# A change to a kernel

A Trainium2 kernel in raw Bass. Each change is traced through the code before it is run; then its result is given, and at the end why.

## The inputs

The reference program's inputs, by name, type and shape:

~~~text
x: float32 [128, 128, 256]
adj: float32 [128, 128, 128]
L0_gnn_W_t: float32 [256, 256]
L0_gnn_b_t: float32 [256]
L0_gnn_W_h: float32 [256, 256]
L0_gnn_theta: float32 [256, 256]
L1_gnn_w_se: float32 [3, 256]
L1_gnn_b_se: float32 [3]
L1_gnn_conv1_w: float32 [256, 256, 1]
L1_gnn_bn1_g: float32 [256]
L1_gnn_bn1_b: float32 [256]
L1_gnn_bn1_m: float32 [256]
L1_gnn_bn1_v: float32 [256]
L1_gnn_conv2_w: float32 [256, 256, 17]
L1_gnn_bn2_g: float32 [256]
L1_gnn_bn2_b: float32 [256]
L1_gnn_bn2_m: float32 [256]
L1_gnn_bn2_v: float32 [256]
L1_gnn_w_msg: float32 [256, 256]
L1_gnn_b_msg: float32 [256]
L1_gnn_w_ih: float32 [768, 512]
L1_gnn_b_ih: float32 [768]
L1_gnn_w_hh: float32 [768, 256]
L1_gnn_b_hh: float32 [768]
~~~

## The kernel

This version passes the check below. Parts that the changes do not touch are left out, as marked.

~~~python
from contextlib import ExitStack
import numpy as np
import concourse.bass as bass
from concourse import mybir
F32 = mybir.dt.float32
F32R = mybir.dt.float32r
ALU = mybir.AluOpType
ACT = mybir.ActivationFunctionType
P = 128
D = 256
KD = D // P
EPS = 1e-5
TAPS = 17
L = P + TAPS // 2
SLOTS = L // 2
REST = (L - P) // 2
CW = 64
CHUNKS = D // CW
def reached(eng, sem, count):
    if isinstance(count, int) and count <= 0:
        return
    eng.wait_ge(sem, count)
def pipeline(eng, units, stages, step, peeled=0, unroll=2):
    first = max(stages, peeled)
    first += -first % unroll
    for i in range(first):
        step(i, i % unroll, i // unroll, lambda s, i=i: 0 <= i - s < units)
    with eng.Fori(first // unroll, units // unroll) as block:
        for u in range(unroll):
# ... lines 30 to 36 stand in the diff
    RING = 4
    PIECES = 4
# ... lines 39 to 49 stand in the diff
        bt_raw = sb("bt_raw", [P, D])
        bt_hr = sb("bt_hr", [P, D], F32R)
        bt_h = sb("bt_h", [P, D])
        bt_l = sb("bt_l", [P, D])
        bt_rows = sb("bt_rows", [P, 2, D], F32R)
        ones0 = sb("ones0", [P, P])
# ... lines 56 to 61 stand in the diff
        xh = sb("xh", [P, 2, KD, 2 * P], F32R)
        xl = sb("xl", [P, 2, KD, 2 * P], F32R)
        ah = sb("ah", [P, 2, 2, P], F32R)
        al = sb("al", [P, 2, 2, P], F32R)
        fh = sb("fh", [P, 2, 2, D], F32R)
        fl = sb("fl", [P, 2, 2, D], F32R)
# ... lines 68 to 80 left out
        neg_half = sb("neg_half", [P, 4])
# ... lines 82 to 85 left out
        dw = sb("dw", [ROWS, GW], F32R)
        tr = sb("tr", [P, TC])
# ... lines 88 to 99 stand in the diff
        s_wl = sem("weights_low")
        s_in = [sem(f"x_adj_loaded{b}") for b in range(RING)]
        s_xn = [sem(f"x_nodes_loaded{b}") for b in range(RING)]
# ... lines 103 to 130 left out
        s_tr = sem("taps_loaded")
        s_th = sem("taps_high")
        s_tl = sem("taps_low")
        s_ts = sem("taps_stored")
# ... lines 135 to 145 stand in the diff
            sp.dma_start(bt_raw[:, :], b_t.partition_broadcast(P)).then_inc(s_w, 16)
            sp.dma_start(mk[:, :], masks).then_inc(s_w, 16)
            sp.dma_start(dw_raw[:, :], dft_w).then_inc(s_w, 16)
# ... lines 149 to 197 stand in the diff
            nc.scalar.activation(w_hi[:, :, :], w_raw[:, :, :], ACT.Copy).then_inc(s_wh, 1)
            nc.scalar.activation(bt_hr[:, :], bt_raw[:, :], ACT.Copy).then_inc(s_wh, 1)
            nc.scalar.activation(dw_hi[:, :], dw_raw[:, :], ACT.Copy).then_inc(s_wh, 1)
            act.wait_ge(s_k, 3)
            nc.scalar.activation(ones[:, :], ones0[:, :], ACT.Copy).then_inc(s_wh, 1)
# ... lines 203 to 208 stand in the diff
                        reached(act, s_hom, p2 - 1)
# ... lines 210 to 223 stand in the diff
                    reached(act, s_ex, p)
                    nc.scalar.activation(below[:, :, :], mix[:, u], ACT.Relu, scale=-1.0).then_inc(s_below, 1)
                    reached(act, s_below, p + 1)
                    reached(act, s_res, p)
                    nc.scalar.activation(ex[:, :, :], below[:, :, :], ACT.Exp, scale=-1.0).then_inc(s_ex, 1)
                if live(1):
                    p = i - 1
                    r = (n - 1) % RING
# ... lines 232 to 239 stand in the diff
                    reached(act, s_hom, p - 1)
# ... lines 241 to 250 stand in the diff
                if live(2):
# ... lines 252 to 259 stand in the diff
                    reached(act, s_out[v], (p - v) * 8)
                    nc.scalar.activation(x1t[:, v], ps_t[:, :, :], ACT.Copy).then_inc(s_x1t, 1)
# ... lines 262 to 270 stand in the diff
            nc.gpsimd.memset(ident[:, :], 0.0).then_inc(s_k, 1)
            nc.gpsimd.memset(neg_half[:, :], -0.5).then_inc(s_k, 1)
            nc.gpsimd.memset(eps[:, :], EPS).then_inc(s_k, 1)
            pool.wait_ge(s_k, 4)
            nc.gpsimd.affine_select(out=ident[:, :], in_=ident[:, :], compare_op=ALU.not_equal, fill=1.0,
                                    base=0, pattern=[[-1, P]], channel_multiplier=1).then_inc(s_k, 1)
# ... lines 277 to 282 stand in the diff
                        reached(pool, s_diff, i - 3)
# ... lines 284 to 294 left out
                if live(4):
# ... lines 296 to 299 left out
                    nc.gpsimd.tensor_tensor(res[:, u], ex[:, :, :], xn[:, n % RING], ALU.add).then_inc(s_res, 1)
                if live(1):
                    p = i - 1
# ... lines 303 to 309 stand in the diff
            dve.wait_ge(s_wh, 3)
            nc.vector.tensor_tensor(w_lo[:, :, :], w_raw[:, :, :], w_hi[:, :, :].bitcast(F32), ALU.subtract).then_inc(s_wl, 1)
            nc.vector.scalar_tensor_tensor(dw[:, :], dw_hi[:, :].bitcast(F32), mk[0:ROWS, 3:4], dw_raw[:, :],
                                           ALU.mult, ALU.add).then_inc(s_wl, 1)
            nc.vector.tensor_tensor(bt_l[:, :], bt_raw[:, :], bt_hr[:, :].bitcast(F32), ALU.subtract).then_inc(s_wl, 1)
            nc.vector.tensor_scalar(bt_h[:, :], bt_hr[:, :].bitcast(F32), mk[:, 0:1], None, ALU.mult).then_inc(s_wl, 1)
            dve.wait_ge(s_wl, 4)
            for b in range(2):
                nc.vector.scalar_tensor_tensor(bt_rows[:, b], bt_l[:, :], mk[:, 1:2], bt_h[:, :], ALU.mult, ALU.add).then_inc(s_wl, 1)
# ... lines 319 to 325 stand in the diff
                    nc.vector.tensor_scalar(sums_eps[:, u, 0:2], ps_deg[:, :, 0], 1e-6, None, ALU.add).then_inc(s_dege, 1)
                if live(5):
                    reached(dve, s_x1, p5 - 1)
                    reached(dve, s_res, p5 + 1)
                    nc.vector.scalar_tensor_tensor(y[:, v], mix[:, v], 0.0, res[:, v], ALU.max, ALU.add).then_inc(s_y, 1)
# ... lines 331 to 368 left out
                if live(2):
                    reached(dve, s_het, p2 + 1)
                    reached(dve, s_hom, p2 - 1)
                    for b in range(2):
# ... lines 373 to 384 stand in the diff
            pe.wait_ge(s_wh, 4)
            pe.wait_ge(s_k, 5)
# ... lines 387 to 398 stand in the diff
                    if b == 0:
# ... lines 400 to 408 stand in the diff
                    reached(pe, s_x1t, i - 7)
                    for b in range(2):
                        nc.tensor.matmul(ps_deg[:, b], al[:, u, b], ones[:, 0:2], start=True, stop=False)
# ... lines 412 to 433 stand in the diff
                    reached(pe, s_x1t, p)
                    reached(pe, s_dege, p2 + 1 if live(2) else pairs)
                    for b in range(2):
                        for c in range(KD):
                            last = nc.tensor.transpose(ps_t[:, c, b * P:b * P + P], x1[:, v, b, c * P:c * P + P], ident[:, :])
                    last.then_inc(s_xp, 1)
                if live(2):
# ... lines 441 to 485 stand in the diff
        hh = sb("hh", [P, 2, B, D], F32R)
        hl = sb("hl", [P, 2, B, D], F32R)
# ... lines 488 to 500 stand in the diff
        s_c1 = sem("conv1_done")
# ... lines 502 to 505 left out
        s_xs = sem("spectrum_summed")
# ... lines 507 to 529 stand in the diff
                    reached(pool, s_xh, p + 1)
                    reached(pool, s_c1, p - 1)
                    nc.gpsimd.tensor_tensor(xl[:, (u - 1) % 2], x[:, r], xh[:, (u - 1) % 2].bitcast(F32), ALU.subtract).then_inc(s_xl, 1)
# ... lines 533 to 546 stand in the diff
                    for b in range(B):
                        reached(act, s_f, B * p + b + 1)
                        reached(act, s_xs, B * (p - 1) + b + 1)
                        nc.scalar.activation(rest[:, b], ps_f[:, b, :, L:2 * L], ACT.Copy).then_inc(s_fr, 1)
                if live(1):
                    p, r = i - 1, (u - 1) % RING
                    at_block = k if r <= u else k - 1
                    reached(act, s_x[r], (at_block + 1) * 16)
                    reached(act, s_c1, p - 1)
                    nc.scalar.activation(xh[:, (u - 1) % 2], x[:, r], ACT.Copy).then_inc(s_xh, 1)
                if live(2):
                    p, r = i - 2, (u - 2) % RING
                    reached(act, s_c1, p + 1)
                    reached(act, s_f, B * (p - 1))
                    nc.scalar.activation(hh[:, u % 2], ps_c[:, r], ACT.Relu).then_inc(s_hh, 1)
# ... lines 562 to 597 stand in the diff
                                                ps_f[:, b, :, 0:L], rest[:, b], ALU.add).then_inc(s_xs, 1)
                if live(2):
                    p, r = i - 2, (u - 2) % RING
                    reached(dve, s_hh, p + 1)
                    reached(dve, s_f, B * (p - 1))
                    nc.vector.scalar_tensor_tensor(hl[:, u % 2], ps_c[:, r], 0.0, hh[:, u % 2].bitcast(F32), ALU.max, ALU.subtract).then_inc(s_hl, 1)
# ... lines 604 to 620 stand in the diff
                        passes = [q for c in range(KD) for q in ((xl, w_h, c), (xh, w_l, c), (xh, w_h, c))]
                        for t, (xx, ww, c) in enumerate(passes):
                            last = nc.tensor.matmul(ps_c[:, r, b], xx[:, v, c, nodes], ww[:, c], start=False,
                                                    stop=(b == B - 1 and t == len(passes) - 1))
                    last.then_inc(s_c1, 1)
                if live(3):
                    p, v = i - 3, (u - 3) % 2
                    reached(pe, s_hl, p + 1)
                    for b in range(B):
                        reached(pe, s_xs, B * (p - 1) + b + 1)
                        for c in range(KD):
                            nc.tensor.matmul(ps_f[:, b, c, 0:2 * L], hh[:, v, b, c * P:c * P + P], f.rearrange("p s d -> p (s d)"), start=True, stop=False)
# ... lines 633 to 656 stand in the diff
        s_yc = sem("products_copied")
# ... lines 658 to 663 left out
        STAGES = 4
        UNROLL = BUFS * SPLIT
        assert REST == BUFS
        def place(s):
            return x_spec[:, :, bass.ds(s, 1)].rearrange("p c o r g -> p c (o r g)")
        def is_rest(s):
            return isinstance(s, int) and s < REST
# ... lines 671 to 681 stand in the diff
                        reached(sp, s_yl, s + 1)
                        for part, rows in enumerate((yh, yl)):
                            sp.dma_start(y_rest[part, :, 2 * s:2 * s + 2], rows[:, s % 2].bitcast(F32)).then_inc(s_rest[s % 2], 16)
                    else:
                        reached(sp, s_ys, s)
                        sp.dma_start(y_spec[bass.ds(2 * s - 2 * REST, 2)].rearrange("d g c -> g d c"), place(s)).then_inc(s_out, 16)
# ... lines 688 to 745 left out
            def step(i, u, k, live):
                if live(2):
                    s, b, v = i - 2, (u - 2) % BUFS, (u - 2) % SPLIT
                    reached(pe, s_wl, s + 1)
                    if isinstance(s, int) and s == BUFS:
                        pe.wait_ge(s_yc, 1)
                    reached(pe, s_ys, s - BUFS)
                    re, im, both = slice(0, 1), slice(1, 2), slice(0, 2)
                    if isinstance(s, int) and s == 0:
                        three_passes(ps[:, b, 0, re], 0, v, re, True, True)
                        three_passes(ps[:, b, 0, im], 1, v, im, True, True).then_inc(s_m, 1)
                    else:
                        three_passes(ps[:, b, 0], 0, v, both, True, False)
                        three_passes(ps[:, b, 0, im], 1, v, re, False, True)
                        three_passes(ps[:, b, 1, re], 1, v, im, True, True).then_inc(s_m, 1)
            pipeline(pe, SLOTS, STAGES, step, unroll=UNROLL)
def phase_c(nc, G, x1_t, y_spec, y_rest, dft_i, dft_r, bn2, masks, adj_t, w_ih, w_hh, w_ms, b_ih, b_hh, b_msg, b_se, form, y_n):
    B = 4
    T = B * P
# ... lines 765 to 768 left out
    with ExitStack() as ctx:
        def sb(name, shape, dt=F32):
            return ctx.enter_context(nc.sbuf_tensor("c_" + name, shape, dt))
        def sem(name):
            return ctx.enter_context(nc.semaphore("c_" + name))
# ... lines 774 to 790 left out
        ident = sb("ident", [P, P])
        neg_half = sb("neg_half", [P, B])
# ... lines 793 to 798 left out
        bn = sb("bn", [P, 4, KD])
# ... lines 800 to 804 left out
        mk = sb("mk", [P, 5])
        yf = sb("yf", [P, 2, B, D])
        yr = sb("yr", [RR, 2, D], F32R)
        yh = sb("yh", [P, B, D], F32R)
        yl = sb("yl", [P, B, D], F32R)
# ... lines 810 to 825 left out
        aa = sb("aa", [P, B, P])
# ... lines 827 to 830 left out
        tr, rr, hn, npre, nn, tz, xa, nb = (work[:, n] for n in range(8))
# ... lines 832 to 837 left out
        shift = sb("shift", [P, B])
# ... lines 839 to 845 left out
        s_w = sem("message_weights_loaded")
        s_wg = [sem("w_hh_loaded"), sem("w_ih_loaded")]
        s_b = sem("biases_loaded")
        s_wh = sem("weights_high")
        s_wl = sem("weights_low")
        s_c = sem("constants")
# ... lines 852 to 870 left out
        s_ch = sem("xconv_high")
        s_cl = sem("xconv_low")
# ... lines 873 to 893 left out
        s_tr = sem("r_tanh")
# ... lines 895 to 911 left out
        ah, al = ahl[:, :, 0], ahl[:, :, 1]
# ... lines 913 to 957 left out
        def _(act):
# ... lines 959 to 976 left out
            def step(i, u, k, live):
# ... lines 978 to 990 left out
                if live(4):
# ... lines 992 to 994 left out
                    for b in range(B):
                        nc.scalar.activation(yo[:, b], ps_y[:, b], ACT.Identity, bias=shift[:, b:b + 1],
                                             scale=rstd[:, b:b + 1]).then_inc(s_yo, 1)
# ... lines 998 to 1062 left out
            def step(i, u, k, live):
                if live(4):
                    go = i - 4
                    reached(pool, s_ve, go + 1)
                    reached(pool, s_yo, B * go)
                    nc.gpsimd.tensor_tensor(rstd[:, :], var_eps[:, :], neg_half[:, :], ALU.pow).then_inc(s_rstd, 1)
# ... lines 1069 to 1242 left out
        def _(pe):
# ... lines 1244 to 1250 left out
            def gate(bank, v, which, j, own, inputs, sums_of=None, ahead_of_last=None):
                cols = slice(which * D + j * P, which * D + j * P + P)
                out = ps_g[:, bank, :]
                terms = []
# ... lines 1255 to 1365 left out
def masks():
# ... lines 1367 to 1377 left out
def transforms():
    nodes = spectrum(np.arange(P))
    taps = spectrum(TAPS // 2 - np.arange(TAPS))
# ... lines 1381 to 1383 left out
    back = 2.0 / L * spectrum(np.arange(P)).T
# ... lines 1385 to 1390 left out
def kernel(**inputs):
# ... lines 1392 to 1395 left out
    G = x.shape[0]
# ... lines 1397 to 1400 left out
    def bn(layer):
        return vector(np.concatenate([a[f"L1_gnn_bn{layer}_{v}"] for v in "gbmv"]), 4)
    nodes, taps, back, over = transforms()
# ... lines 1404 to 1409 left out
        "w_c1": tiles(a["L1_gnn_conv1_w"][:, :, 0]),
# ... lines 1411 to 1432 left out
    x1_t = nc.dram_tensor("x1_t", (P, KD, G * P), F32, kind="Internal").ap()
    taps_s = nc.dram_tensor("taps_s", (16, 3, 2 * TAPS * 2048), F32, kind="Internal").ap()
    w_spec = nc.dram_tensor("w_spec", (KD * CHUNKS, P, L, CW), F32, kind="Internal").ap()
# ... lines 1436 to 1446 stand in the diff
    return r.results[0]["out_y"].reshape(P, G, D).transpose(1, 0, 2)
~~~

## The check

Each version is built for the chip and then run in the instruction-level simulator with its race detector on. The run must end, and the outputs must be finite and agree with the reference within bounds. A version can fail by a data race, a semaphore race, a deadlock, NaN or inf, wrong values, a read of memory that it has not written, or a refusal by the build. The simulator fills memory that was never written with NaN and refuses most reads of bytes that still belong to an earlier tile.

## Change 1, to the kernel above

~~~diff
--- before.py
+++ after.py
@@ -30,7 +30,18 @@
             step(block * unroll + u, u, block, lambda s: True)
     for i in range(units - units % unroll, units + stages - 1):
         step(i, i % unroll, i // unroll, lambda s, i=i: 0 <= i - s < units)
-def phase_a(nc, G, x_n, x_t, adj_t, w0, b_t, masks, x1_t, taps, taps_s, dft_w, w_spec):
+def written_out(units, stages, step, unroll, lead=0):
+    for i in range(-lead, units + stages - 1):
+        step(i, i % unroll, i // unroll, lambda s, i=i: 0 <= i - s < units)
+def kept(keep):
+    half = KD * D
+    w_h = keep[:, 0:half].rearrange("p (c o) -> p c o", c=KD).bitcast(F32R)
+    w_l = keep[:, half:2 * half].rearrange("p (c o) -> p c o", c=KD).bitcast(F32R)
+    shift_rows = keep[:, 2 * half:3 * half].rearrange("p (b d) -> p b d", b=2).bitcast(F32R)
+    f = keep[:, 3 * half:3 * half + 2 * L].rearrange("p (s l) -> p s l", s=2).bitcast(F32R)
+    ones = keep[:, 3 * half + 2 * L:3 * half + 2 * L + P].bitcast(F32R)
+    return w_h, w_l, shift_rows, f, ones
+def phase_a(nc, G, x_n, x_t, adj_t, w0, b_t, masks, x1_t, taps, taps_s, dft_w, w_spec, w_c1, bn1, dft_f, keep, s_spec):
     pairs = G // 2
     ROWS = 3 * 2 * TAPS
     GW = 2 * L
@@ -39,11 +50,13 @@
     PL = L // PIECES
     TB = 4
     TC = 2 * TAPS * TB * 4 * P // P
+    LEAD = TB
     with ExitStack() as ctx:
         def sb(name, shape, dt=F32):
             return ctx.enter_context(nc.sbuf_tensor("a_" + name, shape, dt))
         def sem(name):
             return ctx.enter_context(nc.semaphore("a_" + name))
+        spec = sb("spec", [P, 2, L, CW])
         w_raw = sb("w_raw", [P, KD, 3 * D])
         w_hi = sb("w_hi", [P, KD, 3 * D], F32R)
         w_lo = sb("w_lo", [P, KD, 3 * D], F32R)
@@ -56,6 +69,20 @@
         ones = sb("ones", [P, P], F32R)
         ident = sb("ident", [P, P])
         mk = sb("mk", [P, 5])
+        c_raw = sb("c_raw", [P, KD, D])
+        c_scaled = sb("c_scaled", [P, KD, D])
+        bn = sb("bn", [P, 4, KD])
+        ve = sb("ve", [P, KD])
+        rs = sb("rs", [P, KD])
+        scale = sb("scale", [P, KD])
+        mscale = sb("mscale", [P, KD])
+        shift = sb("shift", [P, KD])
+        diag = sb("diag", [P, 2, KD, P])
+        shift_h = sb("shift_h", [P, D], F32R)
+        shift_l = sb("shift_l", [P, D])
+        shift_m = sb("shift_m", [P, D])
+        f_raw = sb("f_raw", [P, L])
+        c_h, c_l, shift_rows, f, ones_kept = kept(keep)
         xt = sb("xt", [P, RING, KD, 2 * P])
         at = sb("at", [P, RING, 2, P])
         xn = sb("xn", [P, RING, 2, D])
@@ -88,12 +115,12 @@
         th = sb("th", [P, TC], F32R)
         tl = sb("tl", [P, TC], F32R)
         gs = sb("gs", [ROWS, RING, 4, P], F32R)
-        spec = sb("spec", [P, 2, L, CW])
         ps_hh = ctx.enter_context(nc.psum_tensor("a_ps_hh", [P, 4, 2 * D], F32))
         ps_g = ctx.enter_context(nc.psum_tensor("a_ps_g", [P, 2, D], F32))
         ps_hom = ctx.enter_context(nc.psum_tensor("a_ps_hom", [P, 2, D], F32))
         ps_t = ctx.enter_context(nc.psum_tensor("a_ps_t", [P, KD, 2 * P], F32))
         ps_w = ctx.enter_context(nc.psum_tensor("a_ps_w", [P, 2 * D], F32))
+        ps_scale, ps_shift = ps_w[:, 0:D], ps_w[:, D:2 * D]
         ps_deg = ps_t[:, 0, 0:4].rearrange("p (b two) -> p b two", b=2)
         s_w = sem("weights_loaded")
         s_wh = sem("weights_high")
@@ -135,11 +162,18 @@
         s_gs = [sem(f"taps_stacked{b}") for b in range(RING)]
         s_gm = sem("spectra_made")
         s_gw = sem("spectra_copied")
-        s_spec = [sem("spectra_stored0"), sem("spectra_stored1")]
+        s_cw = sem("spectrum_weights_loaded")
+        s_cn = sem("normalisation_steps")
+        s_rs = sem("normalisation_rsqrt")
+        s_bc = sem("normalisation_on_all_partitions")
+        s_ch = sem("spectrum_weights_high")
+        s_cl = sem("spectrum_weights_low")
         block = ctx.enter_context(nc.Block())
         STAGES = 8
         UNROLL = 16
         assert pairs == KD * (D // 8) and UNROLL * 8 == 2 * CW
+        def taps_live(i):
+            return lambda s: 0 <= i + LEAD - s < pairs
         @block.sync
         def _(sp):
             sp.dma_start(w_raw[:, :, :], w0).then_inc(s_w, 16)
@@ -149,49 +183,55 @@
             def step(i, n, k, live):
                 u = n % 2
                 v = 1 - u
+                t, tn, tk = i + LEAD, (i + LEAD) % UNROLL, (i + LEAD) // UNROLL
+                ahead = taps_live(i)
                 if live(0):
                     r = n % RING
                     reached(sp, s_xl, i - RING + 1)
                     reached(sp, s_al, i - RING + 1)
                     sp.dma_start(xt[:, r], x_t[:, :, bass.ts(i, 2 * P)]).then_inc(s_in[r], 16)
                     sp.dma_start(at[:, r], adj_t[:, bass.ts(i, 2 * P)].rearrange("p (b m) -> p b m", b=2)).then_inc(s_in[r], 16)
-                    if n % TB == 0:
-                        m = k * (UNROLL // TB) + n // TB
-                        here = taps[bass.ds(m, 1)]
-                        reached(sp, s_tl, m)
-                        sp.dma_start(tr[:, :], here.rearrange("o p c -> (o p) c")).then_inc(s_tr, 16)
+                if ahead(0) and tn % TB == 0:
+                    m = t // TB
+                    here = taps[bass.ds(m, 1)]
+                    reached(sp, s_tl, m)
+                    sp.dma_start(tr[:, :], here.rearrange("o p c -> (o p) c")).then_inc(s_tr, 16)
                 if live(4):
                     p = i - 4
                     reached(sp, s_res, p - RING + 1)
                     sp.dma_start(xn[:, n % RING], x_n[:, bass.ts(p, 2 * D)].rearrange("p (b d) -> p b d", b=2)).then_inc(s_xn[n % RING], 16)
-                    if n % TB == 0:
-                        m = k * (UNROLL // TB) + n // TB - 1
-                        here = taps_s[bass.ds(m, 1)]
-                        reached(sp, s_tl, m + 1)
-                        for copy, part in enumerate((th, tl, th)):
-                            sp.dma_start(here[:, copy].rearrange("o (p c) -> (o p) c", p=P), part[:, :].bitcast(F32)).then_inc(s_ts, 16)
-                if live(6):
-                    q, r = i - 6, (n - 6) % RING
-                    m, at_step = k * (UNROLL // TB) + (n - 6) // TB, (n - 6) % TB
+                if ahead(4) and tn % TB == 0:
+                    m = t // TB - 1
                     here = taps_s[bass.ds(m, 1)]
+                    reached(sp, s_tl, m + 1)
+                    for copy, part in enumerate((th, tl, th)):
+                        sp.dma_start(here[:, copy].rearrange("o (p c) -> (o p) c", p=P), part[:, :].bitcast(F32)).then_inc(s_ts, 16)
+                if ahead(6):
+                    q, r = t - 6, (t - 6) % RING
+                    m, at_step = (t - 6) // TB, (t - 6) % TB
+                    here = taps_s[bass.ds(m, 1)]
+                    reached(sp, s_gm, 4 * (q - RING + 1))
                     reached(sp, s_ts, 48 * (m + 1))
                     sp.dma_start(gs[:, r].rearrange("p c k -> p (c k)").bitcast(F32),
                                  here.rearrange("o h (r x c) -> (o h r) x c", x=TB, c=4 * P)[:, at_step]).then_inc(s_gs[r], 16)
-                piece = n % 8 - 1
-                if 0 <= piece < PIECES and live(10 + piece):
-                    q = i - 10 - piece
-                    half = (n - 10 - piece) % 16 // 8
+                piece = tn % 8 - 1
+                if 0 <= piece < PIECES and ahead(10 + piece):
+                    q = t - 10 - piece
+                    half = q % 16 // 8
                     reached(sp, s_gw, 4 * (q + 1))
-                    sp.dma_start(w_spec[bass.ds(2 * k - 2 + half, 1), :, piece * PL:piece * PL + PL].rearrange("o p d c -> (o p) d c"),
+                    sp.dma_start(w_spec[bass.ds(2 * tk - 2 + half, 1), :, piece * PL:piece * PL + PL].rearrange("o p d c -> (o p) d c"),
                                  spec[:, half, piece * PL:piece * PL + PL]).then_inc(s_spec[half], 16)
+                if i == pairs - 8:
+                    sp.dma_start(bn[:, :, :], bn1).then_inc(s_cw, 16)
+                    sp.dma_start(c_raw[:, :, :], w_c1).then_inc(s_cw, 16)
+                    sp.dma_start(f_raw[:, :], dft_f).then_inc(s_cw, 16)
                 if live(9):
                     p = i - 9
                     reached(sp, s_x1t, p + 1)
                     sp.dma_start(x1_t[:, :, bass.ts(p, 2 * P)], x1t[:, v]).then_inc(s_out[v], 16)
-            pipeline(sp, pairs, 10 + PIECES, step, unroll=UNROLL)
+            written_out(pairs, 10 + PIECES, step, UNROLL, LEAD)
             for u in range(2):
                 sp.wait_ge(s_out[u], 16 * (pairs // 2))
-                sp.wait_ge(s_spec[u], 16 * PIECES * (KD * CHUNKS // 2))
         @block.scalar
         def _(act):
             act.wait_ge(s_w, 64)
@@ -203,6 +243,8 @@
             def step(i, n, k, live):
                 u = n % 2
                 v = 1 - u
+                t, tn, tk = i + LEAD, (i + LEAD) % UNROLL, (i + LEAD) // UNROLL
+                ahead = taps_live(i)
                 p2 = i - 2
                 def f_high(b):
                     if b == 0:
@@ -210,14 +252,24 @@
                         reached(act, s_root, p2 + 1)
                     reached(act, s_proj, 2 * p2 + b + 1)
                     nc.scalar.activation(fh[:, u, b], ps_hh[:, 2 * u + b, 0:D], ACT.Copy, scale=roots[:, u, b:b + 1])
-                def spectra_out(q, c, back):
-                    at_step = (n - back) % 16
+                def spectra_out(q, c):
+                    at_step = q % 16
                     half, first = at_step // 8, at_step % 8 * 8 + 2 * c
                     if first == 0:
-                        reached(act, s_spec[half], k * 16 * PIECES)
+                        reached(act, s_spec[half], q // 16 * 16 * PIECES)
                     reached(act, s_gm, 4 * q + c + 1)
                     nc.scalar.activation(spec[:, half, :, first:first + 2], ps_w[:, 0:GW].rearrange("p (d j) -> p d j", j=2),
                                          ACT.Copy).then_inc(s_gw, 1)
+                if i == pairs - 2:
+                    act.wait_ge(s_cw, 48)
+                    nc.scalar.activation(f[:, 0], f_raw[:, :], ACT.Copy).then_inc(s_ch, 1)
+                    nc.scalar.activation(ones_kept, ones0[:, :], ACT.Copy)
+                if i == pairs + 4:
+                    act.wait_ge(s_bc, 1)
+                    nc.scalar.activation(shift_h[:, :], ps_shift, ACT.Copy).then_inc(s_ch, 1)
+                if i == pairs + 5:
+                    act.wait_ge(s_cn, 9)
+                    nc.scalar.activation(c_h, c_scaled[:, :, :], ACT.Copy).then_inc(s_ch, 1)
                 if live(4):
                     p = i - 4
                     reached(act, s_mix, p + 1)
@@ -232,8 +284,8 @@
                     reached(act, s_in[r], (k * (UNROLL // RING) + (n - 1) // RING + 1) * (16 * 2))
                     reached(act, s_gp, p - 1)
                     nc.scalar.activation(xh[:, v], xt[:, r], ACT.Copy).then_inc(s_xh, 1)
-                if live(7):
-                    spectra_out(i - 7, 3, 7)
+                if ahead(7):
+                    spectra_out(t - 7, 3)
                 if live(1):
                     p = i - 1
                     r = (n - 1) % RING
@@ -241,10 +293,10 @@
                     nc.scalar.activation(ah[:, v], at[:, r], ACT.Copy).then_inc(s_ah, 1)
                 if live(2):
                     f_high(0)
-                if live(6):
-                    spectra_out(i - 6, 0, 6)
-                if live(1) and n % TB == 1:
-                    m = k * (UNROLL // TB) + n // TB
+                if ahead(6):
+                    spectra_out(t - 6, 0)
+                if ahead(1) and tn % TB == 1:
+                    m = t // TB
                     reached(act, s_tr, 16 * (m + 1))
                     reached(act, s_ts, 48 * m)
                     nc.scalar.activation(th[:, :], tr[:, :], ACT.Copy).then_inc(s_th, 1)
@@ -252,8 +304,8 @@
                     f_high(1)
                     reached(act, s_mix, p2 - 1)
                     nc.scalar.activation(het[:, u], ps_hh[:, 2 * u:2 * u + 2, D:2 * D], ACT.Copy).then_inc(s_het, 1)
-                if live(6):
-                    spectra_out(i - 6, 1, 6)
+                if ahead(6):
+                    spectra_out(t - 6, 1)
                 if live(7):
                     p = i - 7
                     reached(act, s_xp, p + 1)
@@ -262,9 +314,9 @@
                 if live(2):
                     reached(act, s_gp, p2 + 1)
                     nc.scalar.activation(ps_g[:, :, :], ps_g[:, :, :], ACT.Tanh, scale=0.5).then_inc(s_gate, 1)
-                if live(6):
-                    spectra_out(i - 6, 2, 6)
-            pipeline(act, pairs, STAGES, step, unroll=UNROLL)
+                if ahead(6):
+                    spectra_out(t - 6, 2)
+            written_out(pairs, STAGES, step, UNROLL, LEAD)
         @block.gpsimd
         def _(pool):
             nc.gpsimd.memset(ones0[:, :], 1.0).then_inc(s_k, 1)
@@ -277,6 +329,9 @@
             def step(i, n, k, live):
                 u = n % 2
                 v = 1 - u
+                if i == pairs - 2:
+                    pool.wait_ge(s_cn, 1)
+                    nc.gpsimd.tensor_tensor(rs[:, :], ve[:, :], neg_half[:, 0:KD], ALU.pow).then_inc(s_rs, 1)
                 if live(2) or live(6):
                     if live(2):
                         reached(pool, s_dege, i - 1)
@@ -303,7 +358,7 @@
                     reached(pool, s_ah, p + 1)
                     reached(pool, s_hom, p - 1)
                     nc.gpsimd.tensor_tensor(al[:, v], at[:, (n - 1) % RING], ah[:, v].bitcast(F32), ALU.subtract).then_inc(s_al, 1)
-            pipeline(pool, pairs, STAGES, step, unroll=UNROLL)
+            written_out(pairs, STAGES, step, UNROLL, LEAD)
         @block.vector
         def _(dve):
             dve.wait_ge(s_k, 4)
@@ -319,7 +374,40 @@
             def step(i, n, k, live):
                 u = n % 2
                 v = 1 - u
+                t, tn, tk = i + LEAD, (i + LEAD) % UNROLL, (i + LEAD) // UNROLL
+                ahead = taps_live(i)
                 p2, p3, p5, p6 = i - 2, i - 3, i - 5, i - 6
+                if i == pairs - 3:
+                    dve.wait_ge(s_cw, 48)
+                    nc.vector.tensor_scalar(ve[:, :], bn[:, 3], EPS, None, ALU.add).then_inc(s_cn, 1)
+                if i == pairs:
+                    dve.wait_ge(s_rs, 1)
+                    nc.vector.tensor_tensor(scale[:, :], bn[:, 0], rs[:, :], ALU.mult).then_inc(s_cn, 1)
+                    dve.wait_ge(s_cn, 2)
+                    nc.vector.tensor_tensor(mscale[:, :], bn[:, 2], scale[:, :], ALU.mult).then_inc(s_cn, 1)
+                    for c in range(KD):
+                        nc.vector.tensor_scalar(diag[:, 0, c], ident[:, :], scale[:, c:c + 1], None, ALU.mult).then_inc(s_cn, 1)
+                    dve.wait_ge(s_cn, 3)
+                    nc.vector.tensor_tensor(shift[:, :], bn[:, 1], mscale[:, :], ALU.subtract).then_inc(s_cn, 1)
+                    dve.wait_ge(s_cn, 6)
+                    for c in range(KD):
+                        last = nc.vector.tensor_scalar(diag[:, 1, c], ident[:, :], shift[:, c:c + 1], None, ALU.mult)
+                    last.then_inc(s_cn, 1)
+                    dve.wait_ge(s_ch, 1)
+                    nc.vector.tensor_tensor(f[:, 1], f_raw[:, :], f[:, 0].bitcast(F32), ALU.subtract).then_inc(s_cl, 1)
+                if i == pairs + 4:
+                    dve.wait_ge(s_ch, 2)
+                    nc.vector.tensor_tensor(shift_l[:, :], ps_shift, shift_h[:, :].bitcast(F32), ALU.subtract).then_inc(s_cn, 1)
+                    for c in range(KD):
+                        last = nc.vector.tensor_tensor(c_scaled[:, c], c_raw[:, c], ps_scale, ALU.mult)
+                    last.then_inc(s_cn, 1)
+                    nc.vector.tensor_scalar(shift_m[:, :], shift_h[:, :].bitcast(F32), mk[:, 0:1], None, ALU.mult).then_inc(s_cn, 1)
+                if i == pairs + 5:
+                    dve.wait_ge(s_cn, 10)
+                    for b in range(2):
+                        nc.vector.scalar_tensor_tensor(shift_rows[:, b], shift_l[:, :], mk[:, 1:2], shift_m[:, :], ALU.mult, ALU.add).then_inc(s_cl, 1)
+                    dve.wait_ge(s_ch, 3)
+                    nc.vector.tensor_tensor(c_l, c_scaled[:, :, :], c_h.bitcast(F32), ALU.subtract).then_inc(s_cl, 1)
                 if live(2):
                     reached(dve, s_deg, p2 + 1)
                     reached(dve, s_root, p2 - 1)
@@ -373,12 +461,12 @@
                         last = nc.vector.scalar_tensor_tensor(fl[:, u, b], ps_hh[:, 2 * u + b, 0:D], roots[:, u, b:b + 1],
                                                               fh[:, u, b].bitcast(F32), ALU.mult, ALU.subtract)
                     last.then_inc(s_fl, 1)
-                if live(1) and n % TB == 1:
-                    m = k * (UNROLL // TB) + n // TB
+                if ahead(1) and tn % TB == 1:
+                    m = t // TB
                     reached(dve, s_th, m + 1)
                     reached(dve, s_ts, 48 * m)
                     nc.vector.tensor_tensor(tl[:, :], tr[:, :], th[:, :].bitcast(F32), ALU.subtract).then_inc(s_tl, 1)
-            pipeline(dve, pairs, STAGES, step, unroll=UNROLL)
+            written_out(pairs, STAGES, step, UNROLL, LEAD)
         @block.tensor
         def _(pe):
             pe.wait_ge(s_wl, 6)
@@ -387,12 +475,14 @@
             def step(i, n, k, live):
                 u = n % 2
                 v = 1 - u
+                t, tn, tk = i + LEAD, (i + LEAD) % UNROLL, (i + LEAD) // UNROLL
+                ahead = taps_live(i)
                 p2 = i - 2
                 terms = [(xx, ww, c) for c in range(KD) for xx, ww in ((xl, w_hi), (xh, w_lo), (xh, w_hi))]
-                def spectra(q, c, back):
-                    r = (n - back) % RING
+                def spectra(q, c):
+                    r = q % RING
                     if c == 0:
-                        reached(pe, s_gs[r], 16 * (k * (UNROLL // RING) + (n - back) // RING + 1))
+                        reached(pe, s_gs[r], 16 * (q // RING + 1))
                     reached(pe, s_gw, 4 * q + c)
                     nc.tensor.matmul(ps_w[:, 0:GW], gs[:, r, c], dw[:, :], start=True, stop=True).then_inc(s_gm, 1)
                 def project(b):
@@ -400,9 +490,9 @@
                         reached(pe, s_xl, p2 + 1)
                         reached(pe, s_fl, p2 - 1)
                         reached(pe, s_mix, p2 - 1)
-                    for t, (xx, ww, c) in enumerate(terms):
+                    for o, (xx, ww, c) in enumerate(terms):
                         last = nc.tensor.matmul(ps_hh[:, 2 * u + b, :], xx[:, u, c, b * P:b * P + P], ww[:, c, 0:2 * D],
-                                                start=(t == 0), stop=(t == len(terms) - 1))
+                                                start=(o == 0), stop=(o == len(terms) - 1))
                     last.then_inc(s_proj, 1)
                 if live(2):
                     reached(pe, s_al, p2 + 1)
@@ -412,22 +502,22 @@
                         last = nc.tensor.matmul(ps_deg[:, b], ah[:, u, b], ones[:, 0:2], start=False, stop=True)
                     last.then_inc(s_deg, 1)
                     project(0)
-                if live(7):
-                    spectra(i - 7, 3, 7)
+                if ahead(7):
+                    spectra(t - 7, 3)
                 if live(3):
                     p = i - 3
                     reached(pe, s_fl, p + 1)
                     reached(pe, s_diff, p)
                     for b in range(2):
-                        for t, (aa, ff) in enumerate(((al, fh), (ah, fl), (ah, fh))):
-                            last = nc.tensor.matmul(ps_hom[:, b], aa[:, v, b], ff[:, v, b], start=(t == 0), stop=(t == 2))
+                        for o, (aa, ff) in enumerate(((al, fh), (ah, fl), (ah, fh))):
+                            last = nc.tensor.matmul(ps_hom[:, b], aa[:, v, b], ff[:, v, b], start=(o == 0), stop=(o == 2))
                     last.then_inc(s_hom, 1)
-                if live(6):
-                    spectra(i - 6, 0, 6)
+                if ahead(6):
+                    spectra(t - 6, 0)
                 if live(2):
                     project(1)
-                if live(6):
-                    spectra(i - 6, 1, 6)
+                if ahead(6):
+                    spectra(t - 6, 1)
                 if live(7):
                     p = i - 7
                     reached(pe, s_x1, p + 1)
@@ -441,45 +531,35 @@
                     reached(pe, s_gd, p2)
                     nc.tensor.matmul(ps_g.rearrange("p b d -> p (b d)"), ones[:, :], bt_rows.rearrange("p b d -> p (b d)"), start=True, stop=False)
                     for b in range(2):
-                        for t, (xx, ww, c) in enumerate(terms):
+                        for o, (xx, ww, c) in enumerate(terms):
                             last = nc.tensor.matmul(ps_g[:, b], xx[:, u, c, b * P:b * P + P], ww[:, c, 2 * D:3 * D],
-                                                    start=False, stop=(b == 1 and t == len(terms) - 1))
+                                                    start=False, stop=(b == 1 and o == len(terms) - 1))
                     last.then_inc(s_gp, 1)
-                if live(6):
-                    spectra(i - 6, 2, 6)
-            pipeline(pe, pairs, STAGES, step, unroll=UNROLL)
-def phase_spectrum(nc, G, x1_t, w_c1, bn1, masks, dft_f, x_spec):
+                if ahead(6):
+                    spectra(t - 6, 2)
+                if i == pairs + 3:
+                    pe.wait_ge(s_gw, 4 * pairs)
+                    pe.wait_ge(s_cn, 7)
+                    nc.tensor.matmul(ps_scale, ones0[:, :], diag[:, 0].rearrange("p c n -> p (c n)"), start=True, stop=True)
+                    nc.tensor.matmul(ps_shift, ones0[:, :], diag[:, 1].rearrange("p c n -> p (c n)"), start=True, stop=True).then_inc(s_bc, 1)
+            written_out(pairs, STAGES, step, UNROLL, LEAD)
+PAIRS = 3
+def load_filters(sp, w, w_spec, s_w, buffer, slot):
+    sp.dma_start(w[:, buffer].rearrange("p t q s r c -> p (t q) (s r c)"),
+                 w_spec.rearrange("n p d c -> p n d c")[:, :, bass.ds(2 * slot, 4)].rearrange("p n d c -> p n (d c)")
+                 ).then_inc(s_w[buffer], 16)
+def phase_spectrum(nc, G, x1_t, keep, x_spec, s_spec, w, w_spec, s_w):
     B = 2
     T = B * P
     units = G // B
     RING = 4
+    stored = 4 * KD * CHUNKS // 2
     with ExitStack() as ctx:
         def sb(name, shape, dt=F32):
             return ctx.enter_context(nc.sbuf_tensor("s_" + name, shape, dt))
         def sem(name):
             return ctx.enter_context(nc.semaphore("s_" + name))
-        w_raw = sb("w_raw", [P, KD, D])
-        w_scaled = sb("w_scaled", [P, KD, D])
-        w_h = sb("w_h", [P, KD, D], F32R)
-        w_l = sb("w_l", [P, KD, D], F32R)
-        bn = sb("bn", [P, 4, KD])
-        ve = sb("ve", [P, KD])
-        neg_half = sb("neg_half", [P, KD])
-        rs = sb("rs", [P, KD])
-        scale = sb("scale", [P, KD])
-        mscale = sb("mscale", [P, KD])
-        shift = sb("shift", [P, KD])
-        ident = sb("ident", [P, P])
-        diag = sb("diag", [P, 2, KD, P])
-        shift_h = sb("shift_h", [P, D], F32R)
-        shift_l = sb("shift_l", [P, D])
-        shift_m = sb("shift_m", [P, D])
-        shift_rows = sb("shift_rows", [P, B, D], F32R)
-        ones0 = sb("ones0", [P, P])
-        ones = sb("ones", [P, P], F32R)
-        mk = sb("mk", [P, 5])
-        f_raw = sb("f_raw", [P, L])
-        f = sb("f", [P, 2, L], F32R)
+        w_h, w_l, shift_rows, f, ones = kept(keep)
         x = sb("x", [P, RING, KD, T])
         xh = sb("xh", [P, 2, KD, T], F32R)
         xl = sb("xl", [P, 2, KD, T], F32R)
@@ -488,13 +568,6 @@
         rest = sb("rest", [P, B, KD, L])
         ps_c = ctx.enter_context(nc.psum_tensor("s_ps_c", [P, RING, B, D], F32))
         ps_f = ctx.enter_context(nc.psum_tensor("s_ps_f", [P, B, KD, 2 * D], F32))
-        ps_scale, ps_shift = ps_f[:, 0, 0, 0:D], ps_f[:, 0, 1, 0:D]
-        s_w = sem("constants_loaded")
-        s_on = sem("ones_set")
-        s_c = sem("normalisation_steps")
-        s_rs = sem("normalisation_rsqrt_then_rows")
-        s_wh = sem("weights_high")
-        s_wl = sem("weights_low")
         s_x = [sem(f"x1_loaded{b}") for b in range(RING)]
         s_xh = sem("x1_high")
         s_xl = sem("x1_low")
@@ -507,23 +580,17 @@
         block = ctx.enter_context(nc.Block())
         @block.sync
         def _(sp):
-            for dst, src in ((bn[:, :, :], bn1), (w_raw[:, :, :], w_c1), (mk[:, :], masks), (f_raw[:, :], dft_f)):
-                sp.dma_start(dst, src).then_inc(s_w, 16)
             def step(i, u, k, live):
                 if live(0):
                     reached(sp, s_xl, i - RING + 1)
                     sp.dma_start(x[:, u], x1_t[:, :, bass.ts(i, T)]).then_inc(s_x[u], 16)
             pipeline(sp, units, 5, step, unroll=RING)
+            for u in range(2):
+                sp.wait_ge(s_spec[u], 16 * stored)
+            for pair in range(PAIRS):
+                load_filters(sp, w, w_spec, s_w, pair, 2 * pair)
         @block.gpsimd
         def _(pool):
-            nc.gpsimd.memset(ones0[:, :], 1.0).then_inc(s_on, 1)
-            nc.gpsimd.memset(neg_half[:, :], -0.5).then_inc(s_on, 1)
-            nc.gpsimd.memset(ident[:, :], 0.0).then_inc(s_on, 1)
-            pool.wait_ge(s_on, 3)
-            nc.gpsimd.affine_select(out=ident[:, :], in_=ident[:, :], compare_op=ALU.not_equal, fill=1.0,
-                                    base=0, pattern=[[-1, P]], channel_multiplier=1).then_inc(s_on, 1)
-            pool.wait_ge(s_c, 1)
-            nc.gpsimd.tensor_tensor(rs[:, :], ve[:, :], neg_half[:, :], ALU.pow).then_inc(s_rs, 1)
             def step(i, u, k, live):
                 if live(1):
                     p, r = i - 1, (u - 1) % RING
@@ -533,14 +600,6 @@
             pipeline(pool, units, 5, step, unroll=RING)
         @block.scalar
         def _(act):
-            act.wait_ge(s_w, 64)
-            nc.scalar.activation(f[:, 0], f_raw[:, :], ACT.Copy).then_inc(s_wh, 1)
-            act.wait_ge(s_on, 3)
-            nc.scalar.activation(ones[:, :], ones0[:, :], ACT.Copy).then_inc(s_wh, 1)
-            act.wait_ge(s_rs, 2)
-            nc.scalar.activation(shift_h[:, :], ps_shift, ACT.Copy).then_inc(s_wh, 1)
-            act.wait_ge(s_c, 9)
-            nc.scalar.activation(w_h[:, :, :], w_scaled[:, :, :], ACT.Copy).then_inc(s_wh, 1)
             def step(i, u, k, live):
                 if live(4):
                     p = i - 4
@@ -562,36 +621,12 @@
             pipeline(act, units, 5, step, unroll=RING)
         @block.vector
         def _(dve):
-            dve.wait_ge(s_w, 64)
-            nc.vector.tensor_scalar(ve[:, :], bn[:, 3], EPS, None, ALU.add).then_inc(s_c, 1)
-            dve.wait_ge(s_rs, 1)
-            nc.vector.tensor_tensor(scale[:, :], bn[:, 0], rs[:, :], ALU.mult).then_inc(s_c, 1)
-            dve.wait_ge(s_c, 2)
-            nc.vector.tensor_tensor(mscale[:, :], bn[:, 2], scale[:, :], ALU.mult).then_inc(s_c, 1)
-            dve.wait_ge(s_on, 4)
-            for c in range(KD):
-                nc.vector.tensor_scalar(diag[:, 0, c], ident[:, :], scale[:, c:c + 1], None, ALU.mult).then_inc(s_c, 1)
-            dve.wait_ge(s_c, 3)
-            nc.vector.tensor_tensor(shift[:, :], bn[:, 1], mscale[:, :], ALU.subtract).then_inc(s_c, 1)
-            dve.wait_ge(s_c, 6)
-            for c in range(KD):
-                last = nc.vector.tensor_scalar(diag[:, 1, c], ident[:, :], shift[:, c:c + 1], None, ALU.mult)
-            last.then_inc(s_c, 1)
-            dve.wait_ge(s_wh, 3)
-            nc.vector.tensor_tensor(f[:, 1], f_raw[:, :], f[:, 0].bitcast(F32), ALU.subtract).then_inc(s_wl, 1)
-            nc.vector.tensor_tensor(shift_l[:, :], ps_shift, shift_h[:, :].bitcast(F32), ALU.subtract).then_inc(s_c, 1)
-            for c in range(KD):
-                last = nc.vector.tensor_tensor(w_scaled[:, c], w_raw[:, c], ps_scale, ALU.mult)
-            last.then_inc(s_c, 1)
-            nc.vector.tensor_scalar(shift_m[:, :], shift_h[:, :].bitcast(F32), mk[:, 0:1], None, ALU.mult).then_inc(s_c, 1)
-            dve.wait_ge(s_c, 10)
-            for b in range(B):
-                nc.vector.scalar_tensor_tensor(shift_rows[:, b], shift_l[:, :], mk[:, 1:2], shift_m[:, :], ALU.mult, ALU.add).then_inc(s_wl, 1)
-            dve.wait_ge(s_wh, 4)
-            nc.vector.tensor_tensor(w_l[:, :, :], w_scaled[:, :, :], w_h[:, :, :].bitcast(F32), ALU.subtract).then_inc(s_wl, 1)
             def step(i, u, k, live):
                 if live(4):
                     p = i - 4
+                    if isinstance(i, int) and i == 4:
+                        for half in range(2):
+                            dve.wait_ge(s_spec[half], 16 * stored)
                     for b in range(B):
                         reached(dve, s_fr, B * p + b + 1)
                         nc.vector.tensor_tensor(x_spec.rearrange("p c s r g -> p g c (s r)")[:, bass.ds(B * p + b, 1)].rearrange("p o c d -> p (o c) d"),
@@ -604,17 +639,12 @@
             pipeline(dve, units, 5, step, unroll=RING)
         @block.tensor
         def _(pe):
-            pe.wait_ge(s_on, 4)
-            pe.wait_ge(s_c, 7)
-            nc.tensor.matmul(ps_scale, ones0[:, :], diag[:, 0].rearrange("p c n -> p (c n)"), start=True, stop=True)
-            nc.tensor.matmul(ps_shift, ones0[:, :], diag[:, 1].rearrange("p c n -> p (c n)"), start=True, stop=True).then_inc(s_rs, 1)
-            pe.wait_ge(s_wl, 4)
             def step(i, u, k, live):
                 if live(2):
                     p, r, v = i - 2, (u - 2) % RING, u % 2
                     reached(pe, s_xl, p + 1)
                     reached(pe, s_hl, p - RING + 1)
-                    nc.tensor.matmul(ps_c[:, r].rearrange("p b d -> p (b d)"), ones[:, :],
+                    nc.tensor.matmul(ps_c[:, r].rearrange("p b d -> p (b d)"), ones,
                                      shift_rows.rearrange("p b d -> p (b d)"), start=True, stop=False)
                     for b in range(B):
                         nodes = slice(b * P, b * P + P)
@@ -633,24 +663,20 @@
                             last = nc.tensor.matmul(ps_f[:, b, c, 0:L], hl[:, v, b, c * P:c * P + P], f[:, 0], start=False, stop=True)
                         last.then_inc(s_f, 1)
             pipeline(pe, units, 5, step, unroll=RING)
-def phase_product(nc, G, x_spec, w_spec, y_spec, y_rest):
+def phase_product(nc, G, x_spec, w, w_spec, y_spec, y_rest, keep, s_w):
     BUFS = 4
     SPLIT = 3
-    PAIRS = 3
     with ExitStack() as ctx:
         def sb(name, shape, dt=F32):
             return ctx.enter_context(nc.sbuf_tensor("m_" + name, shape, dt))
         def sem(name):
             return ctx.enter_context(nc.semaphore("m_" + name))
-        w = sb("w", [P, PAIRS, KD, CHUNKS, 2, 2, CW])
         wh = sb("wh", [P, SPLIT, KD, CHUNKS, 2, CW], F32R)
         wl = sb("wl", [P, SPLIT, KD, CHUNKS, 2, CW], F32R)
         xh = sb("xh", [P, SPLIT, KD, 2, G], F32R)
         xl = sb("xl", [P, SPLIT, KD, 2, G], F32R)
-        yh = sb("yh", [P, 2, 2, D], F32R)
-        yl = sb("yl", [P, 2, 2, D], F32R)
+        yh, yl = (keep[:, n * 4 * D:(n + 1) * 4 * D].rearrange("p (b r d) -> p b r d", b=2, r=2).bitcast(F32R) for n in range(2))
         ps = ctx.enter_context(nc.psum_tensor("m_ps", [P, BUFS, 2, 2, D], F32))
-        s_w = [sem(f"filters_loaded{b}") for b in range(PAIRS)]
         s_hi = sem("x_then_filters_high")
         s_wl = sem("filters_low")
         s_m = sem("products_done")
@@ -671,11 +697,9 @@
         @block.sync
         def _(sp):
             def step(i, u, k, live):
-                if u % 2 == 0 and live(0):
+                if u % 2 == 0 and live(0) and not (isinstance(i, int) and i < 2 * PAIRS):
                     reached(sp, s_wl, i - 2 * PAIRS + 2)
-                    sp.dma_start(w[:, u // 2 % PAIRS].rearrange("p t q s r c -> p (t q) (s r c)"),
-                                 w_spec.rearrange("n p d c -> p n d c")[:, :, bass.ds(2 * i, 4)].rearrange("p n d c -> p n (d c)")
-                                 ).then_inc(s_w[u // 2 % PAIRS], 16)
+                    load_filters(sp, w, w_spec, s_w, u // 2 % PAIRS, i)
                 if live(7):
                     s = i - 7
                     if is_rest(s):
@@ -1436,11 +1460,16 @@
     y_spec = nc.dram_tensor("y_spec", (P, G, D), F32, kind="Internal").ap()
     y_rest = nc.dram_tensor("y_rest", (2, G, 2 * REST, D), F32, kind="Internal").ap()
     y_n = nc.dram_tensor("out_y", (P, G * D), F32, kind="ExternalOutput").ap()
-    phase_a(nc, G, d["x_n"], d["x_t"], d["adj_t"], d["w0"], d["b_t"], d["masks"], x1_t, d["taps"], taps_s, d["dft_w"], w_spec)
     with ExitStack() as ctx:
+        keep = ctx.enter_context(nc.sbuf_tensor("keep", [P, 8 * D], F32))
+        s_spec = [ctx.enter_context(nc.semaphore(f"spectra_stored{half}")) for half in range(2)]
+        s_w = [ctx.enter_context(nc.semaphore(f"filters_loaded{b}")) for b in range(PAIRS)]
+        phase_a(nc, G, d["x_n"], d["x_t"], d["adj_t"], d["w0"], d["b_t"], d["masks"], x1_t, d["taps"], taps_s, d["dft_w"], w_spec,
+                d["w_c1"], d["bn1"], d["dft_f"], keep, s_spec)
         x_spec = ctx.enter_context(nc.sbuf_tensor("x_spec", [P, KD, SLOTS, 2, G], F32))
-        phase_spectrum(nc, G, x1_t, d["w_c1"], d["bn1"], d["masks"], d["dft_f"], x_spec)
-        phase_product(nc, G, x_spec, w_spec, y_spec, y_rest)
+        w = ctx.enter_context(nc.sbuf_tensor("m_w", [P, PAIRS, KD, CHUNKS, 2, 2, CW], F32))
+        phase_spectrum(nc, G, x1_t, keep, x_spec, s_spec, w, w_spec, s_w)
+        phase_product(nc, G, x_spec, w, w_spec, y_spec, y_rest, keep, s_w)
     phase_c(nc, G, x1_t, y_spec, y_rest, d["dft_i"], d["dft_r"], d["bn2"], d["masks"], d["adj_t"], d["w_ih"], d["w_hh"], d["w_ms"],
             d["b_ih"], d["b_hh"], d["b_msg"], d["b_se"], d["form"], y_n)
     r = run_bass_kernel_spmd(nc, [arrays], core_ids=[0])
~~~

### Trace

1. Hunks in order.
 - Helpers: `written_out` (fully unrolled, starts at -lead) and `kept`, which views `keep` as conv weights high/low, `shift_rows`, `f`, `ones`.
 - `phase_a` buffers: `spec` moves to first; new `c_raw`, `c_scaled`, `bn`, `diag`, `shift_*`, `f_raw`; `ps_scale`/`ps_shift` become halves of the `ps_w` bank; new sems `s_cw`, `s_cn`, `s_rs`, `s_bc`, `s_ch`, `s_cl`; `s_spec` comes from outside.
 - sync: the tap stream runs on `t = i + LEAD`; a new `s_gm` wait; three constant loads at i=56; the final `s_spec` wait is gone.
 - ACT, Pool, DVE, PE: shifted taps, normalisation at i = 61..69, loop variable `t` renamed `o` in PE.
 - `phase_spectrum`: constants come from `keep`; DVE and sync wait on `s_spec`; filter loads for three pairs.
 - `phase_product`: `w`, `s_w` passed in, `yh`/`yl` placed in `keep`, loads for i<6 skipped.
 - `kernel`: outer allocations.

2. Sizes. L=136, SLOTS=68, G=128 from the assert (pairs=64). `kept`: 0:512, 512:1024, 1024:1536, f 1536:1808, ones 1808:1936, inside 2048. `yh` takes 0:1024 and `yl` 1024:2048, both [2,2,256]. All fit.

3. Space. Product: keep 8192 + x_spec 2·68·2·128·4=139264 + w 24576 + wh and wl 24576 + xh and xl 12288 = 208896 bytes, against about 208 KiB. The old total was the same, since `yh`+`yl` were 8192. Spectrum: 172032 + x 8192 + xh/xl 8192 + hh/hl 8192 + rest 2176 = 198784. Phase A grows by about 18 KB, and lines 68 to 80 are left out. The visible part is about 173000 bytes, leaving about 40000 for the hidden working buffers. The total cannot be formed.

4. Loop ranges. Compute engines run i=-4..70, sync i=-4..76. For i<0 every `live(s)` is false, so only taps run. The last spectrum, q=63 c=3, is at t=70, i=66. The last store piece, t=10+3+63=76, is i=72. The last x1 store is i=72. All are inside.

5. Tap indices. At i=-4, t=0: sync loads m=0. At i=-3: ACT waits `s_tr`≥16, writes `th`; DVE writes `tl`. At i=0, t=4: sync waits `s_tl`≥1 and loads m=1, then waits `s_tl`≥1 and stores m=0. At t=6: gs q=0 waits `s_ts`≥48. The final store is t=64, m=15, in range of 16. LEAD=4 keeps `tn % TB == n % TB`.

6. Is `gs[r]` overwritten too early? `reached(sp, s_gm, 4 * (q - RING + 1))` at q=4 waits for 4 matmuls, all of q=0. PE issues q=0 c=3 at t=7 and sync is at t=10, so it is both ordered and reachable. The read wait `16 * (q // RING + 1)` counts one load per use: q=0 →16, q=4 →32. Closed.

7. Spec stores. `tn % 8 = piece+1` gives q≡7 mod 8. q=7, piece 0: t=17, tk=1, half 0, row 0. q=15: t=25, row 1. q=23: t=33, row 2. q=63: t=73, tk=4, half 1, row 7. ACT at q=16 waits `s_spec[0]`≥64 = four stores issued at t=17..20; ACT is at t=22. The next stores into that semaphore wait `s_gw`≥96, so the 64 can only be the first four in full. No cycle: sync at i=16 needs only results of earlier compute steps.

8. Does any loop still clobber `t`? PE loops now use `o`, and `terms` in `project` loops over `o`. DVE uses `t` at its last lines (`m = t // TB`); lines 331 to 368 are left out, so a `t` loop there cannot be judged. The printed DVE loops use b and c.

9. Constants chain. sync at i=56 issues three DMAs, 48 in all. DVE i=61 waits 48, writes `ve` (s_cn 1). Pool i=62 waits 1, writes `rs`; `neg_half` was covered by `pool.wait_ge(s_k, 4)`. DVE i=64: scale 2, mscale 3, diag 4 and 5, shift 6, second diag 7. Each same-engine dependency has its wait: `s_cn, 2` before mscale and diag, 3 before shift, 6 before the second diag. The Trainium skill's "VectorE: DVE Perf Modes" page warns that the pipeline flush does not protect such reads, so these waits are needed, and they are present.

10. Does DVE read `ident` before the affine_select? DVE waits only `s_k`≥4 in print, and the old `s_on, 4` wait is removed. PE waits `s_k`≥5 before any matmul, and DVE's `reached(dve, s_deg, p2 + 1)` follows those matmuls. The fifth increment therefore precedes i=64. Closed through PE.

11. PE i=67 waits `s_gw`≥256; ACT's last copy is at i=66, and ACT i=67 does not wait for the new matmuls. So PE overwrites `ps_w` only after its last reader. The second `start=True` clears has_written bits for the bank, not data (PSUM page), and nothing accumulates, so `ps_scale` survives. Its columns 0:256 and 256:512 are disjoint.

12. ACT i=68 waits `s_bc`, reads `ps_shift`, s_ch 2. DVE i=68 waits 2 before reading the same bank, and ACT no longer touches `ps_w`. There is no collision. s_cn goes 8 (shift_l), 9 (c_scaled), 10 (shift_m). ACT i=69 waits 9, writes `c_h`, s_ch 3; DVE waits 10, writes `shift_rows`, waits 3, writes `c_l`. All are within i≤70. `tensor_tensor(c_raw, ps_scale)` has one PSUM input. GpSimd has no PSUM operand. No cycle.

13. `s_ch`: may the wait for 1 at DVE i=64 be met by a different increment? All increments are ACT's, in its FIFO order, so ≥1 always implies `f[:, 0]` is written. `f[:, 1]` follows it.

14. `ones_kept` has no increment. Its reader is PE in the next block. Later ACT instructions follow in the strict FIFO, and the block boundary separates phases, on which every buffer reuse between phases already depends. The F32R writers are the Copy activations and the DVE operations with the bitcast views as outputs.

15. Spec stores remain in flight past phase A. `spec` occupies bytes 8192..77824, and `x_spec` starts at 8192 and runs to 147456, covering all of it. So `m_w` and the spectrum buffers lie beyond. The first write to `x_spec` is DVE at i=4, which is peeled (first=8), so `isinstance(i, int)` holds; it waits both `s_spec`≥16·16=256 = 4 rows × 4 pieces × 16. Closed.

16. Filter loads: sync waits both halves at 256 before `load_filters`, so DRAM `w_spec` is complete. Slots 0,2,4 go to buffers 0,1,2, matching `u // 2 % PAIRS`. In product, unroll 12 peels at least 12, so i<6 is an int; i=6 waits `s_wl`≥2 and reuses buffer 0. Each `s_w` still starts with one 16 for its first load, and the semaphore lives outside both blocks.

17. `keep` in product: the spectrum's PE reads end with its block before `yh`/`yl` are written. `ones` passed bare is already an AP.

18. Weighing: the riskiest new access is DVE writing `x_spec` over `spec` still being read by DMA, closed by `dve.wait_ge(s_spec[half], 16 * stored)`. Next is the reuse of `ps_w`, closed by `pe.wait_ge(s_gw, 4 * pairs)`. What remains is phase A's space total and left-out DVE lines. The forecast is a pass.

Verdict before the run: it passes the check (chance of passing: 82 in 100).

### Result

The version passed the check. It also gave the right result on a Trainium2 chip.

## Why change 1 passed

A near version read memory that it had not written, or went out of bounds:

~~~text
RuntimeError: Attempt to read data for sbuf tensor a_gs (id: 64) accessed memory that's uninitialized
~~~

From that version to this one:

~~~diff
--- before.py
+++ after.py
@@ -491,7 +491,7 @@
                         reached(pe, s_fl, p2 - 1)
                         reached(pe, s_mix, p2 - 1)
-                    for t, (xx, ww, c) in enumerate(terms):
+                    for o, (xx, ww, c) in enumerate(terms):
                         last = nc.tensor.matmul(ps_hh[:, 2 * u + b, :], xx[:, u, c, b * P:b * P + P], ww[:, c, 0:2 * D],
-                                                start=(t == 0), stop=(t == len(terms) - 1))
+                                                start=(o == 0), stop=(o == len(terms) - 1))
                     last.then_inc(s_proj, 1)
                 if live(2):
@@ -510,6 +510,6 @@
                     reached(pe, s_diff, p)
                     for b in range(2):
-                        for t, (aa, ff) in enumerate(((al, fh), (ah, fl), (ah, fh))):
-                            last = nc.tensor.matmul(ps_hom[:, b], aa[:, v, b], ff[:, v, b], start=(t == 0), stop=(t == 2))
+                        for o, (aa, ff) in enumerate(((al, fh), (ah, fl), (ah, fh))):
+                            last = nc.tensor.matmul(ps_hom[:, b], aa[:, v, b], ff[:, v, b], start=(o == 0), stop=(o == 2))
                     last.then_inc(s_hom, 1)
                 if ahead(6):
@@ -532,7 +532,7 @@
                     nc.tensor.matmul(ps_g.rearrange("p b d -> p (b d)"), ones[:, :], bt_rows.rearrange("p b d -> p (b d)"), start=True, stop=False)
                     for b in range(2):
-                        for t, (xx, ww, c) in enumerate(terms):
+                        for o, (xx, ww, c) in enumerate(terms):
                             last = nc.tensor.matmul(ps_g[:, b], xx[:, u, c, b * P:b * P + P], ww[:, c, 2 * D:3 * D],
-                                                    start=False, stop=(b == 1 and t == len(terms) - 1))
+                                                    start=False, stop=(b == 1 and o == len(terms) - 1))
                     last.then_inc(s_gp, 1)
                 if ahead(6):
~~~

The change makes PE's `step` keep `t = i + LEAD` and use it late in the body, in `spectra(t - 6, 2)`. An inner loop that reuses the name `t` breaks that. The lines that prevent it are `for o, (xx, ww, c) in enumerate(terms)` before the `ps_g` matmuls and `for o, (aa, ff) in enumerate(...)`. The same rename inside `project` is not needed, because a `t` bound there is local to that function.

In the near version the `ps_g` loop binds `t`. At i=2, t is 6 and `ahead(6)` holds, since it depends on `i`. `terms` has 6 entries, so the loop leaves t at 5, and the call becomes `spectra(-1, 2)`. Then r = -1 % 4 = 3. Because c is not 0, no `s_gs` wait is made. The `s_gw` count is 4·(-1)+2 = -2, which `reached` drops. The matmul reads `gs[:, 3, 2]`, but slot 3 is first loaded for q=3, at t=9, i=5. That is likely the read of uninitialised `a_gs` in the message, which names only the tensor.

The `ps_hom` loop is a second source: from i=3 it leaves t at 2, so `spectra(-4, 0)` has an `s_gs` count of 0 and an `s_gw` count of -16, and waits for nothing (its effect alone was not run).

The rule comes from the code: Python scoping, and `reached` returning when the count is not positive. That an unwritten read is refused comes from the message.

The trace in hindsight. The forecast was right. Step 8 decided it: it asked whether PE loops still clobber `t` and closed that with `o`, though it did not follow what the old name would have done. Step 3 left phase A's space total open and step 8 left DVE's hidden lines open; the build and the run settle both. Step 14 rested on the block boundary as an ordering point, and step 15 on buffers being placed in order of allocation, neither of which is printed. The simulator pass agrees with both, and the chip gave the right result.

To carry over. When a step function gains a local that later calls use for slots and wait counts, check every inner loop in the same scope for that name. Where a helper drops non-positive counts, a clobbered index removes the wait silently.
